# A change to a kernel

A Trainium2 kernel in raw Bass. Each change is traced through the code before it is run; then its result is given, and at the end why.

## The inputs

From the reference program:

~~~python
kernel_name = 'mk_prb_d1_jaxref_1024_081cb2'
def setup_inputs(seed: int = 0):
    np.random.seed(seed)
    _w = jnp.asarray
    def _L0_attn_setup():
        import jax, jax.numpy as jnp
        import numpy as np
        import math
        B, T, C = (2, 2048, 1024)
        H = 16
        D = C // H
        def alibi_slopes(n_heads):
            start = 2.0 ** (-2.0 ** (-(math.log2(n_heads) - 3)))
            return jnp.asarray([start * start ** i for i in range(n_heads)], dtype=jnp.float32)
        key = jax.random.key(seed)
        ks = jax.random.split(key, 6)
        x = jax.random.normal(ks[0], (B, T, C), dtype=jnp.float32)
        W_attn = jax.random.normal(ks[1], (C, 3 * C), dtype=jnp.float32) * 0.02
        b_attn = jnp.zeros((3 * C,), dtype=jnp.float32)
        W_proj = jax.random.normal(ks[2], (C, C), dtype=jnp.float32) * 0.02
        b_proj = jnp.zeros((C,), dtype=jnp.float32)
        temperature = jnp.ones((1,), dtype=jnp.float32) * 2.0
        return {'x': x, 'W_attn': W_attn, 'b_attn': b_attn, 'W_proj': W_proj, 'b_proj': b_proj, 'temperature': temperature}
    _L0_attn_in = _L0_attn_setup()
    def _L0_ffn_setup():
        import jax, jax.numpy as jnp
        import numpy as np
        DIM = 1024
        HIDDEN = 3072
        SCALE = 1.0 / 127.0
        def _dequant(w_int, dtype):
            return w_int.astype(dtype) * jnp.asarray(SCALE, dtype)
        key = jax.random.key(seed)
        k_x, k_g, k_u, k_d = jax.random.split(key, 4)
        x = jax.random.normal(k_x, (4, 2048, DIM), dtype=jnp.float32)
        w_gate = jax.random.randint(k_g, (HIDDEN, DIM), -127, 128, dtype=jnp.int32)
        w_up = jax.random.randint(k_u, (HIDDEN, DIM), -127, 128, dtype=jnp.int32)
        w_down = jax.random.randint(k_d, (DIM, HIDDEN), -127, 128, dtype=jnp.int32)
        return {'x': x, 'w_gate': w_gate, 'w_up': w_up, 'w_down': w_down}
    _L0_ffn_in = _L0_ffn_setup()
    _d = {
        "L0_attn_x": _L0_attn_in["x"],
        "L0_attn_W_attn": _L0_attn_in["W_attn"],
        "L0_attn_b_attn": _L0_attn_in["b_attn"],
        "L0_attn_W_proj": _L0_attn_in["W_proj"],
        "L0_attn_b_proj": _L0_attn_in["b_proj"],
        "L0_attn_temperature": _L0_attn_in["temperature"],
        "L0_ffn_w_gate": _L0_ffn_in["w_gate"],
        "L0_ffn_w_up": _L0_ffn_in["w_up"],
        "L0_ffn_w_down": _L0_ffn_in["w_down"],
    }
    _x0 = _d["L0_attn_x"]
    _d["L0_attn_x"] = jax.random.normal(jax.random.fold_in(jax.random.key(seed), 1), (8, 2048, 1024), dtype=_x0.dtype)
    del _x0
    return _d
~~~

## The kernel

This version passes the check below. Parts that the changes do not touch are left out, as marked.

~~~python
import contextlib
import math
import numpy as np
import ml_dtypes
import concourse.bass as bass
import concourse.mybir as mybir
from concourse.bass_utils import run_bass_kernel_spmd
from concourse.alu_op_type import AluOpType
F32 = mybir.dt.float32
BF16 = mybir.dt.bfloat16
I32 = mybir.dt.int32
AF = mybir.ActivationFunctionType
AX = mybir.AxisListType
BF = ml_dtypes.bfloat16
C = 1024
H = 16
HID = 3072
DC = C // 128
HCN = HID // 128
HCP = HCN // 2
NHP = H // 2
KS = 67
KT = 98
VW = 65
NPT = 8
LEAD = 24
NF_ATT = 88
SEMS = (
    "l_id", "l_const", "l_x0", "l_x1", "l_x2", "l_x3", "l_bv", "l_wva", "l_wvb", "l_wv1", "l_bp", "l_wq0", "l_wq1",
    "l_h00", "l_h01", "l_h02", "l_h03", "l_h10", "l_h11", "l_h12", "l_h13",
    "l_gu0", "l_gu1", "s_wd", "l_wd", "l_wp", "s_h0", "s_h1", "s_h2", "s_h3",
    "l_hb0", "l_hb1", "l_yt0", "l_yt1", "l_yt2", "l_yt3", "l_xr0", "l_xr1", "s_out0", "s_out1",
    "g_set", "g_th", "g_s", "g_xr",
    "v_t", "v_cbq", "v_st", "v_ag", "v_rs", "v_xn", "v_q", "v_mx", "v_mc", "v_rc", "v_y", "v_h", "v_out",
    "a_c", "a_sd", "a_xe", "a_v", "a_k", "a_m", "a_e", "a_th", "a_g", "a_b",
    "p_c", "p_xT", "p_v", "p_qk", "p_s", "p_m", "p_t", "p_av", "p_g", "p_u", "p_b", "p_d", "p_dl",
)
def score_groups():
    out = []
    for n in range(4 * H):
        b = n % 4
        for i in range(4):
            for c in range(b):
                out.append((n, i, c * 512, 512, c))
            out.append((n, i, b * 512, (i + 1) * 128, b))
    return out
def key_groups():
    out = []
    for n in range(4 * H):
        b = n % 4
        for kt in range(4 * b):
            out.append((n, [(kt, 0, 0, 512)]))
        out.append((n, [(4 * b, 0, 0, 512)]))
        out.append((n, [(4 * b + 1, 1, 0, 384), (4 * b + 3, 3, 384, 128)]))
        out.append((n, [(4 * b + 2, 2, 0, 256)]))
    return out
def attention_plan(sg, tg):
# ... lines 58 to 66 left out
    qk, qk_half, misc_free = 0, 0, 0
    av_from = 0
    n_yt = 0
    while n_yt < 4 * NHP:
        k = len(steps)
        S, T, A, M = [], None, [], None
# ... lines 73 to 81 left out
        if ready:
            T = t
# ... lines 84 to 96 left out
        if qk_half:
            M = ("qk", qk, 1)
            qk, qk_half = qk + 1, 0
            misc_free = k + 2
        elif k >= misc_free:
            if todo_m and (scum >= m_from[todo_m[0]][0] or s == len(sg)) and k >= m_from[todo_m[0]][1]:
                n = todo_m.pop(0)
                m_at[n] = k
                M = ("m", n, 0)
                misc_free = k + 2
            elif qk < 8 * (NHP - 1) and scum >= 68 * (qk // 8) + 24 + 5 * (qk % 8):
                M = ("qk", qk, 0)
                qk_half = 1
            elif todo_y and k >= y_at[todo_y[0]]:
                n = todo_y.pop(0)
                M = ("yt", n, 0)
# ... lines 113 to 115 left out
def build_program(T):
    NT = T // 128
    NTB = T // 512
    nc = bass.Bass("TRN2", target_bir_lowering=False)
    def din(name, shape, dt):
        return nc.dram_tensor(name, shape, dt, kind="ExternalInput").ap()
# ... lines 122 to 124 left out
    battn_qk = din("battn_qk", [128, 16], F32)
# ... lines 126 to 128 left out
    temp = din("temp", [1, 1], F32)
    wg_r = din("wg_r", [HCP, 128, 2048], I32)
    wu_r = din("wu_r", [HCP, 128, 2048], I32)
    wd_r = din("wd_r", [HCP, 128, 2048], I32)
    ident = din("ident", [128, 128], BF16)
    masks = din("masks", [128, 256], BF16)
    slopes = din("slopes", [H, 3, T], BF16)
    ones_f = din("ones_f", [1, 128], F32)
    out_d = nc.dram_tensor("out", [T, C], F32, kind="ExternalOutput").ap()
    h_sc = nc.dram_tensor("h_sc", [NTB, 128, HCN * 512], BF16, kind="Internal").ap()
    wd_sc = nc.dram_tensor("wd_sc", [HCP, 128, 2048], BF16, kind="Internal").ap()
    st = contextlib.ExitStack()
    with st:
        E = st.enter_context
        sem = {s: E(nc.semaphore(s)) for s in SEMS}
        def sb(stack, name, shape, dt):
            return stack.enter_context(nc.sbuf_tensor(name, shape, dt))
        ident_s = sb(st, "ident_s", [128, 128], BF16)
        mask_s = sb(st, "mask_s", [128, 256], BF16)
        onesf_s = sb(st, "onesf_s", [1, 128], F32)
        bqk_s = sb(st, "bqk_s", [128, 16], F32)
        bv_b = sb(st, "bv_b", [128, DC], BF16)
        temp_s = sb(st, "temp_s", [1, 1], F32)
        t8_s = sb(st, "t8_s", [1, 1], F32)
        c11_s = sb(st, "c11_s", [1, 1], F32)
        eps_s = sb(st, "eps_s", [128, 1], F32)
        cvec_s = sb(st, "cvec_s", [128, 1], F32)
        cbq_s = sb(st, "cbq_s", [128, 8], F32)
        nm = [sb(st, f"nm{i}", [128, 4 * KT], BF16) for i in range(2)]
        with contextlib.ExitStack() as s6:
            hb1 = sb(s6, "hb1", [128, HCN * 512], BF16)
        xnT = sb(st, "xnT", [128, DC * T], BF16)
        wgbuf = [sb(st, f"wgbuf{i}", [128, 2048], BF16) for i in range(2)]
        wubuf = [sb(st, f"wubuf{i}", [128, 2048], BF16) for i in range(2)]
        wpj_b = sb(st, "wpj_b", [128, DC * C], BF16)
# ... lines 164 to 166 left out
        YT = sb(st, "YT", [128, NHP * T], BF16)
# ... lines 168 to 199 left out
        with contextlib.ExitStack() as s4:
            ps_s = s4.enter_context(nc.psum_tensor("ps_s", [128, 1024], F32))
            ps_t = s4.enter_context(nc.psum_tensor("ps_t", [128, 1024], F32))
            ps_y = s4.enter_context(nc.psum_tensor("ps_y", [128, 512], F32))
            ps_m = s4.enter_context(nc.psum_tensor("ps_m", [128, 512], F32))
            ps_gu = s4.enter_context(nc.psum_tensor("ps_gu", [128, 1024], F32))
        with contextlib.ExitStack() as s5:
            ps_dn = s5.enter_context(nc.psum_tensor("ps_dn", [128, 2048], F32))
# ... lines 208 to 211 left out
        NU = 4 * H
# ... lines 213 to 215 left out
        NF = NTB * HCN
        def gu_of(f):
            return (f // 4, f % 4) if f < NF_ATT else (f // 8 * 2 + f % 2, f % 8 // 2)
        v_units = [(tt, 0) for tt in range(8)] + [(tt, 1) for tt in range(8)]
        v_units += [(tt, half) for tt in range(8, NT) for half in range(2)]
        FM = [NF_ATT * 16 * (k + 1) // len(steps) for k in range(len(steps))]
# ... lines 222 to 225 left out
        m_users = [("a_k", 4)]
        def m_free(n):
            return m_users[n]
        n_q, n_k = 4, 4
        for _, _, _, M in steps:
            if M is None:
                continue
            if M[0] == "m":
                m_users.append(("a_m", M[1] + 1))
            elif M[0] == "qk" and M[2]:
                if M[1] % 2:
                    n_k += 1
                    m_users.append(("a_k", n_k))
                else:
                    n_q += 1
                    m_users.append(("v_q", n_q))
        def pair_done(p):
            return T0[8 * (p + 1)]
        def units_ended(k, r):
            m0 = FM[k - 1] if k else 0
            return [f for f in range(NF_ATT) if m0 <= 16 * f + r < FM[k]]
        @block.sync
        def _(e):
            def shift(p, tc, k_not_q):
                par = p % 2
                if k_not_q:
                    e.wait_ge(sem["a_k"], 4 * p + tc + 1)
                else:
                    e.wait_ge(sem["v_q"], 4 * p + tc + 1)
                for j in range(2):
                    e.dma_start(out=(kx if k_not_q else qx)[par][j][0:64, tc * 512:(tc + 1) * 512],
                                in_=(kst if k_not_q else qst)[64 * j:64 * j + 64, tc * 512:(tc + 1) * 512]
                                ).then_inc(sem[f"l_h{par}{tc}"], 16)
            def pair_slopes(p):
                for j in range(2):
                    e.dma_start(out=kx[p % 2][j][64:67, :], in_=slopes[2 * p + j, :, :]).then_inc(
                        sem[f"l_h{p % 2}0"], 16)
            def store_h(f):
                hc, tb = gu_of(f)
                e.wait_ge(sem["v_h"], f + 1)
                e.dma_start(out=h_sc[tb, :, hc * 512:(hc + 1) * 512], in_=hst[f % 4][:, :]).then_inc(
                    sem[f"s_h{tb}"], 16)
            for i in range(NT):
                if i == 2:
                    e.wait_ge(sem["l_wva"], 16)
                if i == 8:
                    e.wait_ge(sem["l_wq0"], 16)
                if i >= 4:
                    e.wait_ge(sem["v_xn"], i - 3)
                e.dma_start(out=xstage[i % 4][:, :], in_=xin[i * 128:(i + 1) * 128, :]).then_inc(
                    sem[f"l_x{i % 4}"], 16)
            e.wait_ge(sem["g_set"], 7)
            pair_slopes(0)
            for tc in range(NTB):
                shift(0, tc, False)
                shift(0, tc, True)
            for k, (_, t, _, M) in enumerate(steps):
                if M is not None and M[0] == "qk" and M[2]:
                    p, u = M[1] // 8 + 1, M[1] % 8
                    if u == 0:
                        if p == 1:
                            e.wait_ge(sem["g_set"], 13)
                        else:
                            e.wait_ge(sem["p_t"], pair_done(p - 2))
# ... lines 290 to 294 left out
                    e.wait_ge(sem["v_y"], n + 1)
# ... lines 296 to 330 left out
        def _(e):
            def cast_qk(p):
                e.dma_start(out=wqk_b[p % 2][:, :], in_=wqk_r[p, :, :]).then_inc(sem[f"l_wq{p % 2}"], 16)
            def cast_gu(j):
                e.dma_start(out=wgbuf[j % 2][:, :], in_=wg_r[j, :, :]).then_inc(sem[f"l_gu{j % 2}"], 16)
                e.dma_start(out=wubuf[j % 2][:, :], in_=wu_r[j, :, :]).then_inc(sem[f"l_gu{j % 2}"], 16)
            e.dma_start(out=bv_b[:, :], in_=battn_v[:, :]).then_inc(sem["l_bv"], 16)
            def set_rows(q, k):
                for j in range(2):
                    e.wait_ge(sem["g_set"], k + 3 * j)
                    e.memset(qx[q][j][64:96, :].bitcast(I32), 0x3F803F80).then_inc(sem["g_set"], 1)
                    e.wait_ge(sem["g_set"], k + 3 * j + 1)
                    e.memset(kx[q][j][64:96, :].bitcast(I32), 0).then_inc(sem["g_set"], 1)
                    e.wait_ge(sem["g_set"], k + 3 * j + 2)
                    e.memset(kx[q][j][96:98, :].bitcast(I32), 0x3F803F80).then_inc(sem["g_set"], 1)
            e.memset(Vt.rearrange("p (g d) -> p g d", d=VW)[:, :, 64:65], 1.0).then_inc(sem["g_set"], 1)
            e.wait_ge(sem["l_x0"], 16)
            e.dma_start(out=wv_b[:, 0:2048], in_=wv_r[0, :, 0:2048]).then_inc(sem["l_wva"], 16)
            e.wait_ge(sem["l_x1"], 16)
            e.dma_start(out=wv_b[:, 2048:4096], in_=wv_r[0, :, 2048:4096]).then_inc(sem["l_wvb"], 16)
            e.wait_ge(sem["l_x2"], 32)
            cast_qk(0)
            e.wait_ge(sem["l_x3"], 32)
            e.dma_start(out=wv_b[:, 4096:6144], in_=wv_r[1, :, 0:2048]).then_inc(sem["l_wv1"], 16)
            e.wait_ge(sem["l_wq0"], 16)
            e.dma_start(out=wv_b[:, 6144:8192], in_=wv_r[1, :, 2048:4096]).then_inc(sem["l_wv1"], 16)
            set_rows(0, 1)
            e.wait_ge(sem["v_xn"], NT - 4)
            cast_gu(0)
            cast_qk(1)
            set_rows(1, 7)
            e.wait_ge(sem["g_set"], 13)
            def silu(f):
                e.wait_ge(sem["a_th"], f + 1)
                e.tensor_scalar(th_s[f % 2][:, :], th_s[f % 2][:, :], 1.0, 1.0, AluOpType.add,
                                AluOpType.mult).then_inc(sem["g_th"], 1)
                e.wait_ge(sem["g_th"], f + 1)
                e.wait_ge(sem["a_g"], f + 1)
                if f >= 2:
                    e.wait_ge(sem["v_h"], f - 1)
                e.tensor_tensor(gs_s[f % 2][:, :], th_s[f % 2][:, :], gh_s[f % 2][:, :],
                                AluOpType.mult).then_inc(sem["g_s"], 1)
            for f in range(NF):
                silu(f)
# ... lines 375 to 399 left out
                    e.wait_ge(sem["v_out"], 2 * (tt - 1))
# ... lines 401 to 403 left out
                    e.wait_ge(sem["a_b"], 2)
# ... lines 405 to 408 left out
        def _(e):
            def evac_q(p, tc):
                e.wait_ge(sem["p_qk"], 8 * p + 2 * tc + 1)
                if p:
                    e.wait_ge(sem[f"l_h{(p - 1) % 2}{tc}"], (96 if tc == 0 else 64) * ((p - 1) // 2 + 1))
                e.tensor_scalar(qst[:, tc * 512:(tc + 1) * 512], ps_m[:, :], cvec_s[:, :],
                                cbq_s[:, p:p + 1], AluOpType.mult, AluOpType.add).then_inc(sem["v_q"], 1)
            def gate_times_up(f):
                e.wait_ge(sem["g_s"], f + 1)
                e.wait_ge(sem["p_u"], f + 1)
                if f >= NF_ATT + 4:
                    e.wait_ge(sem[f"s_h{gu_of(f - 4)[1]}"], 16 * HCN)
                elif f >= 4:
                    e.wait_ge(sem[f"s_h{f % 4}"], 16 * (f // 4))
                e.scalar_tensor_tensor(hst[f % 4][:, :], ps_gu[:, 512:1024], 1.0 / 127.0, gs_s[f % 2][:, :],
                                       AluOpType.mult, AluOpType.mult).then_inc(sem["v_h"], 1)
            e.memset(eps_s[:, :], 1e-5)
            e.memset(nm[0][:, :], 0.0)
            e.memset(nm[1][:, :], 0.0).then_inc(sem["v_t"], 1)
            def statistics(i):
                b = i % 4
                e.wait_ge(sem[f"l_x{b}"], 16 * (i // 4 + 1))
                for k in range(2):
                    e.bn_stats(st6[b][:, 6 * k:6 * k + 6], xstage[b][:, k * 512:(k + 1) * 512]).then_inc(
                        sem["v_st"], 1)
                e.wait_ge(sem["v_st"], 2 * i + 2)
                e.bn_aggr(mv[b][:, :], st6[b][:, :]).then_inc(sem["v_ag"], 1)
            def normalise(i):
                b = i % 4
                e.wait_ge(sem["a_sd"], i + 1)
                e.reciprocal(rs[b][:, :], sd[b][:, :]).then_inc(sem["v_rs"], 1)
                e.wait_ge(sem["v_rs"], i + 1)
                e.wait_ge(sem["v_ag"], i + 1)
                if i >= 4:
                    e.wait_ge(sem["p_xT"], i - 3)
                e.tensor_scalar(xn_st[b][:, :], xstage[b][:, :], mv[b][:, 0:1], rs[b][:, :],
                                AluOpType.subtract, AluOpType.mult).then_inc(sem["v_xn"], 1)
            statistics(0)
            statistics(1)
            normalise(0)
            normalise(1)
            e.wait_ge(sem["l_const"], 16 * 4)
            e.tensor_scalar(t8_s[0:1, :], temp_s[0:1, :], 8.0, None, AluOpType.mult).then_inc(sem["v_t"], 1)
            e.wait_ge(sem["v_t"], 2)
            e.reciprocal(c11_s[0:1, :], t8_s[0:1, :]).then_inc(sem["v_t"], 1)
            statistics(2)
            normalise(2)
            statistics(3)
            normalise(3)
            for i in range(4, 8):
                statistics(i)
                normalise(i)
            e.wait_ge(sem["a_c"], 1)
            e.tensor_scalar(cbq_s[:, :], bqk_s[:, 0:8], cvec_s[:, :], None, AluOpType.mult).then_inc(
                sem["v_cbq"], 1)
            e.wait_ge(sem["v_cbq"], 1)
            evac_q(0, 0)
            evac_q(0, 1)
            statistics(8)
            normalise(8)
            statistics(9)
            for i in range(9, NT):
                if i + 1 < NT:
                    statistics(i + 1)
                normalise(i)
                if i == 13:
                    evac_q(0, 2)
            evac_q(0, NTB - 1)
            y_due = []
            n_qk = 4
            for k, (S, _, A, M) in enumerate(steps):
                for n in y_due:
# ... lines 481 to 483 left out
                    e.wait_ge(sem["p_av"], T0[n + 1])
                    e.reciprocal(rc[:, par * 4:par * 4 + 4].unsqueeze(2), y3[:, :, 64:65]).then_inc(
                        sem["v_rc"], 1)
                    e.wait_ge(sem["v_rc"], n + 1)
                    if p and j == 0:
                        e.wait_ge(sem[f"l_yt{b}"], 16 * p)
                    e.scalar_tensor_tensor(
                        ysb[b].rearrange("p (i d) -> p i d", d=128)[:, :, j * 64:j * 64 + 64],
                        y3[:, :, 0:64], 127.0,
                        rc[:, par * 4:par * 4 + 4].unsqueeze(2).broadcast_to([128, 4, 64]),
                        AluOpType.mult, AluOpType.mult).then_inc(sem["v_y"], 1)
                y_due = [tg[a][0] for a in A if T0[tg[a][0] + 1] == a + 1]
                for s in S:
# ... lines 497 to 499 left out
                    e.wait_ge(sem["p_s"], s + 1)
                    e.tensor_reduce(cm[:, c0:c0 + 1], ps_s[:, s % 2 * 512:s % 2 * 512 + w], AX.X,
                                    AluOpType.max, negate=True).then_inc(sem["v_mx"], 1)
                    if S0[n + 1] == s + 1:
                        c3 = cm[:, par * 16:par * 16 + 16].rearrange("p (i c) -> p i c", c=4)
                        f3 = nmf[:, par * 4:par * 4 + 4].unsqueeze(2)
                        n3 = nm[par].rearrange("p (i c) -> p i c", c=KT)
                        c = MC0[n]
                        e.wait_ge(sem["v_mx"], s + 1)
                        if n == 0:
                            e.wait_ge(sem["v_t"], 1)
                        if b:
                            e.tensor_reduce(f3, c3[:, :, 0:b + 1], AX.X, AluOpType.min).then_inc(
                                sem["v_mc"], 1)
                            src = f3
                            c += 1
                            e.wait_ge(sem["v_mc"], c)
                        else:
                            src = c3[:, :, 0:1]
                        if n >= 2:
                            e.wait_ge(sem["p_m"], n - 1)
                        e.tensor_copy(n3[:, :, 96:97], src).then_inc(sem["v_mc"], 1)
                        e.wait_ge(sem["v_mc"], c + 1)
                        e.tensor_tensor(n3[:, :, 97:98], src, n3[:, :, 96:97], AluOpType.subtract).then_inc(
                            sem["v_mc"], 1)
                if M is not None and M[0] == "qk" and M[2] and M[1] % 2 == 0:
                    evac_q(M[1] // 8 + 1, M[1] % 8 // 2)
                for f in units_ended(k, 15):
                    gate_times_up(f)
            for f in range(NF_ATT, NF):
                gate_times_up(f)
            for tt in range(NT):
                e.wait_ge(sem["g_xr"], tt + 1)
                if tt >= 2:
                    e.wait_ge(sem[f"s_out{tt % 2}"], 16 * (tt // 2))
                for half in range(2):
# ... lines 536 to 540 left out
                    e.scalar_tensor_tensor(outsb[tt % 2][:, half * 512:(half + 1) * 512],
                                           ps_dn[:, bk * 512:(bk + 1) * 512], 1.0 / 127.0,
                                           xres[tt % 2][:, half * 512:(half + 1) * 512],
                                           AluOpType.mult, AluOpType.add).then_inc(sem["v_out"], 1)
        @block.scalar
        def _(e):
            def evac_k(p, tc):
                e.wait_ge(sem["p_qk"], 8 * p + 2 * tc + 2)
                if p:
                    e.wait_ge(sem[f"l_h{(p - 1) % 2}{tc}"], (96 if tc == 0 else 64) * ((p - 1) // 2 + 1))
                e.activation(kst[:, tc * 512:(tc + 1) * 512], (ps_m if p else ps_y)[:, :], AF.Identity,
                             bias=bqk_s[:, 8 + p:9 + p]).then_inc(sem["a_k"], 1)
            def tanh_gate(f):
                e.wait_ge(sem["p_g"], f + 1)
                if f >= 2:
                    e.wait_ge(sem["g_s"], f - 1)
                e.activation(th_s[f % 2][:, :], ps_gu[:, 0:512], AF.Tanh, scale=0.5 / 127.0).then_inc(
                    sem["a_th"], 1)
                e.activation(gh_s[f % 2][:, :], ps_gu[:, 0:512], AF.Copy, scale=0.5 / 127.0).then_inc(
                    sem["a_g"], 1)
            e.dma_start(out=ident_s[:, :], in_=ident[:, :]).then_inc(sem["l_id"], 16)
            for dst, src in ((onesf_s[:, :], ones_f[:, :]), (temp_s[:, :], temp[:, :]),
                             (bqk_s[:, :], battn_qk[:, :]), (mask_s[:, :], masks[:, :])):
                e.dma_start(out=dst, in_=src).then_inc(sem["l_const"], 16)
            e.wait_ge(sem["v_t"], 1)
            e.activation(sd[3][:, :], eps_s[:, :], AF.Sqrt)
            V3 = Vt.rearrange("p (g d) -> p g d", d=VW)
            def deviation(i):
                e.wait_ge(sem["v_ag"], i + 1)
                e.activation(sd[i % 4][:, :], mv[i % 4][:, 1:2], AF.Sqrt, bias=eps_s[:, :]).then_inc(
                    sem["a_sd"], 1)
            def evac_x(i):
                e.wait_ge(sem["p_xT"], i + 1)
                e.activation(xT3[:, :, i * 128:(i + 1) * 128],
                             (ps_gu if i % 2 else ps_s).rearrange("p (d t) -> p d t", d=DC),
                             AF.Copy).then_inc(sem["a_xe"], 1)
            def evac_v(n0, n1):
                for n in range(n0, n1):
                    tt, half = v_units[n]
                    e.wait_ge(sem["p_v"], n + 1)
                    if n == 0:
                        e.wait_ge(sem["g_set"], 1)
                    e.activation(V3[:, tt * H + half * 8:tt * H + half * 8 + 8, 0:64],
                                 ps_t[:, n % 2 * 512:n % 2 * 512 + 512].rearrange("p (g d) -> p g d", d=64),
                                 AF.Copy).then_inc(sem["a_v"], 1)
            deviation(0)
            deviation(1)
# ... lines 588 to 594 left out
            evac_x(3)
            e.wait_ge(sem["p_c"], 1)
            e.activation(cvec_s[:, :], ps_m[:, 0:1], AF.Copy).then_inc(sem["a_c"], 1)
            for i in range(4, 8):
                deviation(i)
                evac_v(i - 2, i - 1)
                evac_x(i)
            evac_v(6, 8)
            evac_k(0, 0)
            evac_k(0, 1)
            evac_v(8, 10)
            deviation(8)
            evac_v(10, 11)
            evac_x(8)
            evac_v(11, 12)
            deviation(9)
            evac_v(12, 14)
            evac_x(9)
            evac_v(14, 16)
            for i in range(8, NT):
                if 9 <= i < NT - 1:
                    evac_x(i + 1)
                evac_v(2 * i, 2 * i + 1)
                if i + 2 < NT:
                    deviation(i + 2)
                evac_v(2 * i + 1, 2 * i + 2)
                if i == 12:
                    evac_k(0, 2)
            evac_k(0, NTB - 1)
            for k, (_, t, _, M) in enumerate(steps):
                if t is not None:
                    n, pieces = tg[t]
# ... lines 627 to 630 left out
                    e.activation(pt[t % NPT][:, 0:w], ps_t[:, t % 2 * 512:t % 2 * 512 + w], AF.Exp).then_inc(
                        sem["a_e"], 1)
                for f in units_ended(k, 7):
                    tanh_gate(f)
                if M is None:
                    continue
                if M[0] == "m":
                    n = M[1]
                    h, b = n // 4, n % 4
                    e.wait_ge(sem["p_m"], n + 1)
                    e.activation(qx[h // 2 % 2][h % 2][96:98, b * 512:(b + 1) * 512], ps_m[96:98, :],
                                 AF.Copy).then_inc(sem["a_m"], 1)
                elif M[0] == "qk" and M[2] and M[1] % 2:
                    evac_k(M[1] // 8 + 1, M[1] % 8 // 2)
            for f in range(NF_ATT, NF):
                tanh_gate(f)
            e.wait_ge(sem["v_h"], NF)
            for half in range(2):
                e.wait_ge(sem["p_b"], half + 1)
                e.activation(bias_b[:, half * 512:(half + 1) * 512], (ps_m if half else ps_y)[:, :],
                             AF.Copy).then_inc(sem["a_b"], 1)
            for tt in range(NT):
                if tt < NT - 1:
                    e.wait_ge(sem["v_out"], 2 * tt + 2)
                    e.dma_start(out=out_d[tt * 128:(tt + 1) * 128, :], in_=outsb[tt % 2][:, :]).then_inc(
                        sem[f"s_out{tt % 2}"], 16)
                    continue
                for half in range(2):
                    e.wait_ge(sem["v_out"], 2 * tt + half + 1)
                    e.dma_start(out=out_d[tt * 128:(tt + 1) * 128, half * 512:(half + 1) * 512],
                                in_=outsb[tt % 2][:, half * 512:(half + 1) * 512]).then_inc(
                                    sem[f"s_out{tt % 2}"], 16)
            e.wait_ge(sem["s_out0"], 16 * NT // 2)
            e.wait_ge(sem["s_out1"], 16 * (NT // 2 + 1))
        @block.tensor
        def _(e):
            def q_or_k(p, u, ps, dcs):
                f0 = (u % 2) * 128
                tc = u // 2
                for dc in dcs:
                    mm = e.matmul(ps[:, :], wqk_b[p % 2][:, f0 + dc * 256:f0 + dc * 256 + 128],
                                  xnT[:, dc * T + tc * 512:dc * T + (tc + 1) * 512],
                                  start=(dc == 0), stop=(dc == DC - 1))
                return mm
# ... lines 675 to 682 left out
                        e.wait_ge(sem["a_g"], f)
                    if r == 8 and f:
                        e.wait_ge(sem["v_h"], f)
# ... lines 686 to 694 left out
            def transpose_x(i):
                e.wait_ge(sem["v_xn"], i + 1)
                if i >= 2:
                    e.wait_ge(sem["a_xe"], i - 1)
                for dc in range(DC):
                    mm = e.matmul((ps_gu if i % 2 else ps_s)[:, dc * 128:dc * 128 + 128],
                                  xn_st[i % 4][:, dc * 128:(dc + 1) * 128], ident_s[:, :],
                                  start=(dc % 4 == 0), stop=(dc % 4 == 3))
                mm.then_inc(sem["p_xT"], 1)
            def values(n0, n1):
                for n in range(n0, n1):
                    tt, half = v_units[n]
                    e.wait_ge(sem["a_xe"], tt + 1)
                    if n >= 2:
                        e.wait_ge(sem["a_v"], n - 1)
                    for dc in range(DC):
                        if n == 0 and dc == 0:
                            e.wait_ge(sem["l_wva"], 16)
                        if n == 0 and dc == 4:
                            e.wait_ge(sem["l_wvb"], 16)
                        mm = e.matmul(ps_t[:, n % 2 * 512:n % 2 * 512 + 512],
                                      xnT[:, dc * T + tt * 128:dc * T + (tt + 1) * 128],
                                      wv_b[:, half * 4096 + dc * 512:half * 4096 + dc * 512 + 512],
                                      start=(dc == 0), stop=(dc == DC - 1))
                    mm.then_inc(sem["p_v"], 1)
            def first_qk(tc):
                e.wait_ge(sem["a_xe"], 4 * tc + 4)
                if tc == 0:
                    e.wait_ge(sem["l_wq0"], 16)
                    e.wait_ge(sem["a_c"], 1)
                else:
                    e.wait_ge(sem["v_q"], tc)
                    e.wait_ge(sem["a_k"], tc)
                q_or_k(0, 2 * tc, ps_m, range(DC)).then_inc(sem["p_qk"], 1)
                q_or_k(0, 2 * tc + 1, ps_y, range(DC)).then_inc(sem["p_qk"], 1)
            e.wait_ge(sem["l_id"], 16)
            transpose_x(0)
            transpose_x(1)
            values(0, 2)
            transpose_x(2)
            transpose_x(3)
            e.wait_ge(sem["v_t"], 3)
            e.wait_ge(sem["l_const"], 16 * 4)
            e.matmul(ps_m[:, 0:1], onesf_s[0:1, :], c11_s[0:1, :], start=True, stop=True).then_inc(
                sem["p_c"], 1)
            for i in range(4, 8):
                values(i - 2, i - 1)
                transpose_x(i)
            values(6, 8)
            first_qk(0)
            first_qk(1)
            e.wait_ge(sem["l_wv1"], 32)
            values(8, 11)
            transpose_x(8)
            values(11, 14)
            transpose_x(9)
            values(14, 16)
            for i in range(8, NT):
                if 9 <= i < NT - 1:
                    transpose_x(i + 1)
                values(2 * i, 2 * i + 2)
                if i == 11 or i == 15:
                    first_qk(i // 4)
            e.wait_ge(sem["v_q"], NTB)
            e.wait_ge(sem["a_k"], NTB)
            e.wait_ge(sem["a_v"], 2 * NT)
            e.wait_ge(sem["g_set"], 7)
            n_m = 0
            for k, (S, t, A, M) in enumerate(steps):
                m0 = FM[k - 1] if k else 0
                mid = m0 + (FM[k] - m0 + 1) // 2
                if t is not None:
                    n, pieces = tg[t]
                    h, b = n // 4, n % 4
                    q_, k_ = qx[h // 2 % 2][h % 2], kx[h // 2 % 2][h % 2]
                    c0 = t % 2 * 512
                    if t >= 2:
                        e.wait_ge(sem["a_e"], t - 1)
                    if T0[n] == t:
                        e.wait_ge(sem["a_m"], n + 1)
                    for x, (kt, i0, off, w) in enumerate(pieces):
                        last = x == len(pieces) - 1
                        diag = kt >= 4 * b
                        mm = e.matmul(ps_t[:, c0 + off:c0 + off + w], k_[0:KT, kt * 128:(kt + 1) * 128],
                                      q_[0:KT, b * 512 + i0 * 128:(b + 1) * 512],
                                      start=(x == 0), stop=(last and not diag))
                        if diag:
                            mm = e.matmul(ps_t[:, c0 + off:c0 + off + 128], ident_s[:, :], mask_s[:, 128:256],
                                          start=False, stop=last)
                    mm.then_inc(sem["p_t"], 1)
                gate_up(m0, mid)
                for s in S:
# ... lines 787 to 791 left out
                    if s >= 2:
                        e.wait_ge(sem["v_mx"], s - 1)
                    if S0[n] == s and h % 2 == 0:
                        e.wait_ge(sem[f"l_h{par}{b}"], (96 if b == 0 else 64) * (h // 4 + 1))
                    diag = c0 == b * 512
                    mm = e.matmul(ps_s[:, r0:r0 + w], q_[0:KS, b * 512 + i * 128:b * 512 + (i + 1) * 128],
# ... lines 798 to 803 left out
                for a in A:
                    n, pieces = tg[a]
                    h = n // 4
                    e.wait_ge(sem["a_e"], a + 1)
                    if T0[n] == a and n:
                        e.wait_ge(sem["v_y"], n)
                    for x, (kt, i0, off, w) in enumerate(pieces):
                        for i in range(i0, 4):
                            c0 = off + (i - i0) * 128
                            mm = e.matmul(ps_y[:, i * VW:(i + 1) * VW], pt[a % NPT][:, c0:c0 + 128],
                                          Vt[:, (kt * H + h) * VW:(kt * H + h + 1) * VW],
                                          start=(T0[n] == a and x == 0 and i == i0),
                                          stop=(T0[n + 1] == a + 1 and i == 3))
                    mm.then_inc(sem["p_av"], 1)
                if M is None or M[0] == "yt":
                    continue
                if not (M[0] == "qk" and M[2]):
                    e.wait_ge(sem[m_free(n_m)[0]], m_free(n_m)[1])
                if M[0] == "m":
                    n = M[1]
                    e.wait_ge(sem["v_mc"], MC0[n + 1])
                    for i in range(4):
                        mm = e.matmul(ps_m[0:KT, i * 128:(i + 1) * 128], nm[n % 2][:, i * KT:(i + 1) * KT],
                                      ident_s[:, :], start=(i == 0), stop=(i == 3))
                    mm.then_inc(sem["p_m"], 1)
                    n_m += 1
                elif M[2] == 0:
                    if M[1] % 8 == 0:
                        p = M[1] // 8 + 1
                        e.wait_ge(sem[f"l_wq{p % 2}"], 16 * (p // 2 + 1))
                    q_or_k(M[1] // 8 + 1, M[1] % 8, ps_m, range(0, 4))
                else:
                    q_or_k(M[1] // 8 + 1, M[1] % 8, ps_m, range(4, 8)).then_inc(sem["p_qk"], 1)
                    n_m += 1
            gate_up(NF_ATT * 16, NF * 16)
# ... lines 839 to 851 left out
            e.wait_ge(sem["v_mx"], len(sg))
            e.wait_ge(sem["a_e"], len(tg))
# ... lines 854 to 866 left out
            for tt in range(NT):
                tb, ts = divmod(tt, 4)
                if tt >= 2:
                    e.wait_ge(sem["v_out"], 2 * (tt - 1))
                if tt == NT - 1:
                    for kind in range(DC + HCN):
                        mm = out_part(tt, kind, 0, kind == DC + HCN - 1)
                    mm.then_inc(sem["p_dl"], 1)
                    for kind in range(DC + HCN):
                        mm = out_part(tt, kind, 1, kind == DC + HCN - 1)
                    mm.then_inc(sem["p_d"], 1)
                    continue
                for kind in range(DC + HCN):
# ... lines 880 to 883 left out
                    for half in range(2):
                        mm = out_part(tt, kind, half, kind == DC + HCN - 1)
                mm.then_inc(sem["p_d"], 1)
    return nc
def _consts(T):
    start = 2.0 ** (-(2.0 ** -(math.log2(H) - 3)))
    slopes = np.array([start * start ** i for i in range(H)], dtype=np.float32)
    rest = slopes.astype(np.float64)[:, None] * np.arange(T, dtype=np.float64)[None, :]
    parts = []
    for _ in range(3):
        parts.append(rest.astype(np.float32).astype(BF))
        rest = rest - parts[-1].astype(np.float64)
    i = np.arange(128)
    masks = np.zeros((128, 256), dtype=np.float32)
    masks[:, 0:128][i[None, :] > i[:, None]] = -1e38
    masks[:, 128:256][i[:, None] > i[None, :]] = -1e38
    return {
        "ident": np.eye(128, dtype=BF),
        "masks": masks.astype(BF),
        "slopes": np.ascontiguousarray(np.stack(parts, axis=1)),
        "ones_f": np.ones((1, 128), dtype=np.float32),
    }
def make_inputs(xb, W_attn, b_attn, W_proj, b_proj, temperature, wg, wu, wd, T):
    con = _consts(T)
    wgr = np.ascontiguousarray(
        wg.reshape(HCP, 2, 128, DC, 128).transpose(0, 4, 1, 3, 2).reshape(HCP, 128, 2048))
# ... lines 910 to 930 left out
def kernel(L0_attn_x, L0_attn_W_attn, L0_attn_b_attn, L0_attn_W_proj,
           L0_attn_b_proj, L0_attn_temperature, L0_ffn_w_gate, L0_ffn_w_up,
           L0_ffn_w_down):
    T = int(L0_attn_x.shape[1])
# ... lines 935 to 949 left out
~~~

## The check

Each version is built for the chip and then run in the instruction-level simulator with its race detector on. The run must end, and the outputs must be finite and agree with the reference within bounds. A version can fail by a data race, a semaphore race, a deadlock, NaN or inf, wrong values, a read of memory that it has not written, or a refusal by the build. The simulator fills memory that was never written with NaN and refuses most reads of bytes that still belong to an earlier tile.

## Change 1, to the kernel above

~~~diff
--- before.py
+++ after.py
@@ -20,7 +20,7 @@
 HCP = HCN // 2
 NHP = H // 2
 KS = 67
-KT = 98
+KT = 104
 VW = 65
 NPT = 8
 LEAD = 24
@@ -31,8 +31,8 @@
     "l_gu0", "l_gu1", "s_wd", "l_wd", "l_wp", "s_h0", "s_h1", "s_h2", "s_h3",
     "l_hb0", "l_hb1", "l_yt0", "l_yt1", "l_yt2", "l_yt3", "l_xr0", "l_xr1", "s_out0", "s_out1",
     "g_set", "g_th", "g_s", "g_xr",
-    "v_t", "v_cbq", "v_st", "v_ag", "v_rs", "v_xn", "v_q", "v_mx", "v_mc", "v_rc", "v_y", "v_h", "v_out",
-    "a_c", "a_sd", "a_xe", "a_v", "a_k", "a_m", "a_e", "a_th", "a_g", "a_b",
+    "v_t", "v_cbq", "v_st", "v_ag", "v_rs", "v_xn", "v_q", "v_mx", "v_mc", "v_m", "v_rc", "v_y", "v_h", "v_out",
+    "a_c", "a_sd", "a_xe", "a_v", "a_k", "a_e", "a_th", "a_g", "a_b",
     "p_c", "p_xT", "p_v", "p_qk", "p_s", "p_m", "p_t", "p_av", "p_g", "p_u", "p_b", "p_d", "p_dl",
 )
 def score_groups():
@@ -132,6 +132,7 @@
     wd_r = din("wd_r", [HCP, 128, 2048], I32)
     ident = din("ident", [128, 128], BF16)
     masks = din("masks", [128, 256], BF16)
+    tiles = din("tiles", [8, 512], BF16)
     slopes = din("slopes", [H, 3, T], BF16)
     ones_f = din("ones_f", [1, 128], F32)
     out_d = nc.dram_tensor("out", [T, C], F32, kind="ExternalOutput").ap()
@@ -145,6 +146,7 @@
             return stack.enter_context(nc.sbuf_tensor(name, shape, dt))
         ident_s = sb(st, "ident_s", [128, 128], BF16)
         mask_s = sb(st, "mask_s", [128, 256], BF16)
+        tile_s = sb(st, "tile_s", [128, 512], BF16)
         onesf_s = sb(st, "onesf_s", [1, 128], F32)
         bqk_s = sb(st, "bqk_s", [128, 16], F32)
         bv_b = sb(st, "bv_b", [128, DC], BF16)
@@ -154,7 +156,7 @@
         eps_s = sb(st, "eps_s", [128, 1], F32)
         cvec_s = sb(st, "cvec_s", [128, 1], F32)
         cbq_s = sb(st, "cbq_s", [128, 8], F32)
-        nm = [sb(st, f"nm{i}", [128, 4 * KT], BF16) for i in range(2)]
+        nm = [sb(st, f"nm{i}", [128, KT], BF16) for i in range(2)]
         with contextlib.ExitStack() as s6:
             hb1 = sb(s6, "hb1", [128, HCN * 512], BF16)
         xnT = sb(st, "xnT", [128, DC * T], BF16)
@@ -231,7 +233,7 @@
             if M is None:
                 continue
             if M[0] == "m":
-                m_users.append(("a_m", M[1] + 1))
+                m_users.append(("v_m", M[1] + 1))
             elif M[0] == "qk" and M[2]:
                 if M[1] % 2:
                     n_k += 1
@@ -266,10 +268,8 @@
                 e.dma_start(out=h_sc[tb, :, hc * 512:(hc + 1) * 512], in_=hst[f % 4][:, :]).then_inc(
                     sem[f"s_h{tb}"], 16)
             for i in range(NT):
-                if i == 2:
+                if i == 3:
                     e.wait_ge(sem["l_wva"], 16)
-                if i == 8:
-                    e.wait_ge(sem["l_wq0"], 16)
                 if i >= 4:
                     e.wait_ge(sem["v_xn"], i - 3)
                 e.dma_start(out=xstage[i % 4][:, :], in_=xin[i * 128:(i + 1) * 128, :]).then_inc(
@@ -342,17 +342,16 @@
                     e.wait_ge(sem["g_set"], k + 3 * j + 1)
                     e.memset(kx[q][j][64:96, :].bitcast(I32), 0).then_inc(sem["g_set"], 1)
                     e.wait_ge(sem["g_set"], k + 3 * j + 2)
-                    e.memset(kx[q][j][96:98, :].bitcast(I32), 0x3F803F80).then_inc(sem["g_set"], 1)
+                    e.memset(kx[q][j][96:KT, :].bitcast(I32), 0x3F803F80).then_inc(sem["g_set"], 1)
             e.memset(Vt.rearrange("p (g d) -> p g d", d=VW)[:, :, 64:65], 1.0).then_inc(sem["g_set"], 1)
             e.wait_ge(sem["l_x0"], 16)
             e.dma_start(out=wv_b[:, 0:2048], in_=wv_r[0, :, 0:2048]).then_inc(sem["l_wva"], 16)
             e.wait_ge(sem["l_x1"], 16)
             e.dma_start(out=wv_b[:, 2048:4096], in_=wv_r[0, :, 2048:4096]).then_inc(sem["l_wvb"], 16)
-            e.wait_ge(sem["l_x2"], 32)
+            e.wait_ge(sem["l_wvb"], 16)
             cast_qk(0)
-            e.wait_ge(sem["l_x3"], 32)
+            e.wait_ge(sem["l_wq0"], 16)
             e.dma_start(out=wv_b[:, 4096:6144], in_=wv_r[1, :, 0:2048]).then_inc(sem["l_wv1"], 16)
-            e.wait_ge(sem["l_wq0"], 16)
             e.dma_start(out=wv_b[:, 6144:8192], in_=wv_r[1, :, 2048:4096]).then_inc(sem["l_wv1"], 16)
             set_rows(0, 1)
             e.wait_ge(sem["v_xn"], NT - 4)
@@ -454,23 +453,19 @@
             statistics(2)
             normalise(2)
             statistics(3)
-            normalise(3)
-            for i in range(4, 8):
-                statistics(i)
-                normalise(i)
-            e.wait_ge(sem["a_c"], 1)
-            e.tensor_scalar(cbq_s[:, :], bqk_s[:, 0:8], cvec_s[:, :], None, AluOpType.mult).then_inc(
-                sem["v_cbq"], 1)
-            e.wait_ge(sem["v_cbq"], 1)
-            evac_q(0, 0)
-            evac_q(0, 1)
-            statistics(8)
-            normalise(8)
-            statistics(9)
-            for i in range(9, NT):
+            for i in range(3, NT):
                 if i + 1 < NT:
                     statistics(i + 1)
                 normalise(i)
+                if i == 5:
+                    e.wait_ge(sem["a_c"], 1)
+                    e.tensor_scalar(cbq_s[:, :], bqk_s[:, 0:8], cvec_s[:, :], None, AluOpType.mult).then_inc(
+                        sem["v_cbq"], 1)
+                    e.wait_ge(sem["v_cbq"], 1)
+                if i == 6:
+                    evac_q(0, 0)
+                if i == 8:
+                    evac_q(0, 1)
                 if i == 13:
                     evac_q(0, 2)
             evac_q(0, NTB - 1)
@@ -503,7 +498,7 @@
                     if S0[n + 1] == s + 1:
                         c3 = cm[:, par * 16:par * 16 + 16].rearrange("p (i c) -> p i c", c=4)
                         f3 = nmf[:, par * 4:par * 4 + 4].unsqueeze(2)
-                        n3 = nm[par].rearrange("p (i c) -> p i c", c=KT)
+                        n3 = nm[par][:, 96:KT].rearrange("p (i c) -> p i c", c=2)
                         c = MC0[n]
                         e.wait_ge(sem["v_mx"], s + 1)
                         if n == 0:
@@ -518,12 +513,21 @@
                             src = c3[:, :, 0:1]
                         if n >= 2:
                             e.wait_ge(sem["p_m"], n - 1)
-                        e.tensor_copy(n3[:, :, 96:97], src).then_inc(sem["v_mc"], 1)
+                        e.tensor_copy(n3[:, :, 0:1], src).then_inc(sem["v_mc"], 1)
                         e.wait_ge(sem["v_mc"], c + 1)
-                        e.tensor_tensor(n3[:, :, 97:98], src, n3[:, :, 96:97], AluOpType.subtract).then_inc(
+                        e.tensor_tensor(n3[:, :, 1:2], src, n3[:, :, 0:1], AluOpType.subtract).then_inc(
                             sem["v_mc"], 1)
                 if M is not None and M[0] == "qk" and M[2] and M[1] % 2 == 0:
                     evac_q(M[1] // 8 + 1, M[1] % 8 // 2)
+                if M is not None and M[0] == "m":
+                    n = M[1]
+                    h, b = n // 4, n % 4
+                    e.wait_ge(sem["p_m"], n + 1)
+                    e.tensor_tensor(
+                        qx[h // 2 % 2][h % 2][96:KT, b * 512:(b + 1) * 512].rearrange("p (i q) -> p i q", i=4),
+                        ps_m[96:KT, 0:128].unsqueeze(1).broadcast_to([8, 4, 128]),
+                        tile_s[96:KT, :].rearrange("p (i q) -> p i q", i=4), AluOpType.mult).then_inc(
+                            sem["v_m"], 1)
                 for f in units_ended(k, 15):
                     gate_times_up(f)
             for f in range(NF_ATT, NF):
@@ -560,7 +564,8 @@
                     sem["a_g"], 1)
             e.dma_start(out=ident_s[:, :], in_=ident[:, :]).then_inc(sem["l_id"], 16)
             for dst, src in ((onesf_s[:, :], ones_f[:, :]), (temp_s[:, :], temp[:, :]),
-                             (bqk_s[:, :], battn_qk[:, :]), (mask_s[:, :], masks[:, :])):
+                             (bqk_s[:, :], battn_qk[:, :]), (mask_s[:, :], masks[:, :]),
+                             (tile_s[96:KT, :], tiles[:, :])):
                 e.dma_start(out=dst, in_=src).then_inc(sem["l_const"], 16)
             e.wait_ge(sem["v_t"], 1)
             e.activation(sd[3][:, :], eps_s[:, :], AF.Sqrt)
@@ -598,26 +603,28 @@
             for i in range(4, 8):
                 deviation(i)
                 evac_v(i - 2, i - 1)
+                if i == 6:
+                    evac_k(0, 0)
                 evac_x(i)
-            evac_v(6, 8)
-            evac_k(0, 0)
+            evac_v(6, 7)
+            deviation(8)
+            evac_v(7, 8)
             evac_k(0, 1)
-            evac_v(8, 10)
-            deviation(8)
-            evac_v(10, 11)
+            evac_v(8, 9)
+            deviation(9)
+            evac_v(9, 11)
             evac_x(8)
-            evac_v(11, 12)
-            deviation(9)
-            evac_v(12, 14)
+            evac_v(11, 13)
+            deviation(10)
+            evac_v(13, 14)
             evac_x(9)
             evac_v(14, 16)
             for i in range(8, NT):
-                if 9 <= i < NT - 1:
-                    evac_x(i + 1)
-                evac_v(2 * i, 2 * i + 1)
+                if i + 3 < NT:
+                    deviation(i + 3)
                 if i + 2 < NT:
-                    deviation(i + 2)
-                evac_v(2 * i + 1, 2 * i + 2)
+                    evac_x(i + 2)
+                evac_v(2 * i, 2 * i + 2)
                 if i == 12:
                     evac_k(0, 2)
             evac_k(0, NTB - 1)
@@ -634,13 +641,7 @@
                     tanh_gate(f)
                 if M is None:
                     continue
-                if M[0] == "m":
-                    n = M[1]
-                    h, b = n // 4, n % 4
-                    e.wait_ge(sem["p_m"], n + 1)
-                    e.activation(qx[h // 2 % 2][h % 2][96:98, b * 512:(b + 1) * 512], ps_m[96:98, :],
-                                 AF.Copy).then_inc(sem["a_m"], 1)
-                elif M[0] == "qk" and M[2] and M[1] % 2:
+                if M[0] == "qk" and M[2] and M[1] % 2:
                     evac_k(M[1] // 8 + 1, M[1] % 8 // 2)
             for f in range(NF_ATT, NF):
                 tanh_gate(f)
@@ -739,9 +740,10 @@
                 sem["p_c"], 1)
             for i in range(4, 8):
                 values(i - 2, i - 1)
+                if i == 6:
+                    first_qk(0)
                 transpose_x(i)
             values(6, 8)
-            first_qk(0)
             first_qk(1)
             e.wait_ge(sem["l_wv1"], 32)
             values(8, 11)
@@ -750,8 +752,8 @@
             transpose_x(9)
             values(14, 16)
             for i in range(8, NT):
-                if 9 <= i < NT - 1:
-                    transpose_x(i + 1)
+                if i + 2 < NT:
+                    transpose_x(i + 2)
                 values(2 * i, 2 * i + 2)
                 if i == 11 or i == 15:
                     first_qk(i // 4)
@@ -771,7 +773,7 @@
                     if t >= 2:
                         e.wait_ge(sem["a_e"], t - 1)
                     if T0[n] == t:
-                        e.wait_ge(sem["a_m"], n + 1)
+                        e.wait_ge(sem["v_m"], n + 1)
                     for x, (kt, i0, off, w) in enumerate(pieces):
                         last = x == len(pieces) - 1
                         diag = kt >= 4 * b
@@ -822,10 +824,8 @@
                 if M[0] == "m":
                     n = M[1]
                     e.wait_ge(sem["v_mc"], MC0[n + 1])
-                    for i in range(4):
-                        mm = e.matmul(ps_m[0:KT, i * 128:(i + 1) * 128], nm[n % 2][:, i * KT:(i + 1) * KT],
-                                      ident_s[:, :], start=(i == 0), stop=(i == 3))
-                    mm.then_inc(sem["p_m"], 1)
+                    e.matmul(ps_m[0:KT, 0:128], nm[n % 2][:, :], ident_s[:, :], start=True,
+                             stop=True).then_inc(sem["p_m"], 1)
                     n_m += 1
                 elif M[2] == 0:
                     if M[1] % 8 == 0:
@@ -893,6 +893,7 @@
     for _ in range(3):
         parts.append(rest.astype(np.float32).astype(BF))
         rest = rest - parts[-1].astype(np.float64)
+    tiles = np.repeat(np.repeat(np.eye(4, dtype=np.float32), 2, axis=0), 128, axis=1)
     i = np.arange(128)
     masks = np.zeros((128, 256), dtype=np.float32)
     masks[:, 0:128][i[None, :] > i[:, None]] = -1e38
@@ -900,6 +901,7 @@
     return {
         "ident": np.eye(128, dtype=BF),
         "masks": masks.astype(BF),
+        "tiles": tiles.astype(BF),
         "slopes": np.ascontiguousarray(np.stack(parts, axis=1)),
         "ones_f": np.ones((1, 128), dtype=np.float32),
     }
~~~

### Trace

1. The diff, hunk by hunk.
 - `KT` goes 98 → 104. This changes the rows of `qx`/`kx` used by the T matmuls and the width of `nm`.
 - `SEMS`: `a_m` leaves and `v_m` comes in.
 - New input `tiles` [8, 512] bf16 and new SBUF `tile_s` [128, 512] bf16. `nm` shrinks from [128, 4*KT] to [128, KT].
 - `m_users` now names `v_m`.
 - sync: the `l_wva` wait moves from i==2 to i==3, and the `l_wq0` wait at i==8 goes.
 - gpsimd: the third memset covers `kx` rows 96:104. Weight DMAs are chained on `l_wvb` and `l_wq0` instead of `l_x2`, `l_x3`.
 - vector: the prologue is reordered, with `evac_q(0,0)` at i==6 and `evac_q(0,1)` at i==8. The `nm` view has 8 columns, and a new `tensor_tensor` writes `qx[96:KT]`.
 - scalar: a fifth DMA on `l_const`, a reordered prologue, and the "m" activation removed.
 - tensor: `first_qk(0)` moves into i==6, transposes run two ahead, the T wait is on `v_m`, and one matmul replaces four for "m".
 - host: `tiles` is added to `_consts`.

2. Arithmetic of the new stabiliser. `nm` columns 96..103 hold (i, c): hi at 96+2i, lo at 97+2i. The matmul `ps_m[0:KT, 0:128]` against `ident_s` puts column 96+2i+c on partition 96+2i+c. `np.repeat(np.repeat(np.eye(4), 2, axis=0), 128, axis=1)` makes row 2i+c equal to one exactly in columns 128i..128i+127. After the multiply, `qx` row 96+2i+c holds the value only in query block i. The `kx` rows 96:104 are bf16 ones (0x3F80 twice per I32), so block i receives hi+lo from its own two rows and zero from the other six. Columns 0..95 of `nm` stay zero from the memset. The values are right.

3. Legality of the new vector operation. It has one PSUM input (`ps_m`), one SBUF input and an SBUF output, all starting at partition 96. The Trainium skill's PSUM page allows a Vector instruction at most one PSUM tensor input, so the pair is allowed. `ps_m[96:KT,0:128].unsqueeze(1).broadcast_to([8, 4, 128])` matches the [8, 4, 128] views. The allocations of `qx` and `kx` are in left-out lines. SBUF: `tile_s` adds 1024 bytes per partition, while the two `nm` shrink from 784 to 208 each, saving 1152. The total falls.

4. Does the reordered prologue close a cycle? First trips: DVE i=3 runs `statistics(4)` then `normalise(3)`, and PE takes `transpose_x(3)` and the `p_c` matmul, then ACT raises `a_c`. At i==5 DVE waits for `a_c`, after `normalise(5)`, which needs only `p_xT` 2. At i==6 DVE waits for `p_qk` 1; PE reaches `first_qk(0)` after `values(4, 5)`, needing `a_xe` 4, `l_wq0` and `a_c`, none of which depends on that evacuation. ACT's `evac_k(0,0)` then meets `p_qk` 2.
 Middle: `deviation(8)` needs `v_ag` 9, from `statistics(8)` at DVE i=7, issued before `normalise(7)`. `evac_q(0,1)` at i==8 needs `p_qk` 3 from `first_qk(1)`, which needs `a_xe` 8, `v_q` 1 and `a_k` 1. `deviation(10)` needs `statistics(10)` at DVE i=9, past `evac_q(0,1)`; PE has supplied that by then.
 Late: ACT i=12 runs `deviation(15)`, needing `statistics(15)` at DVE i=14, which follows `evac_q(0,2)`. That waits for `p_qk` 5 from PE i=11, whose `values(22, 24)` need `a_v` 22, reached at ACT i=10. No cycle is found.

5. Weight loads. `l_wva` waits for `l_x0` 16, raised by x load 0, and sync stops only at i==3, so loads 0..2 are out by then. `l_wvb` needs `l_x1` 16. Then `cast_qk(0)` follows `l_wvb`, and the `l_wv1` pair follows `l_wq0`. PE waits `l_wv1` at 32, the full count of two DMAs. These close.

6. The "m" handover. On ACT the removed block carried one wait, `p_m` n+1; the DVE block carries the same. `m_users` says `("v_m", M[1] + 1)`, so the next user of `ps_m` waits for the DVE read, and T waits `v_m` n+1 before reading `qx`. On DVE the neighbours are `evac_q` before and `gate_times_up` after, on other buffers. PE's M in step k needs `v_mc` `MC0[n+1]`, raised by DVE score work ahead of the new block. The choice of step for "m" is in `attention_plan`, partly left out.

7. Who writes `tile_s` before the first read? ACT issues `(tile_s[96:KT, :], tiles[:, :])` as the fifth DMA of the loop, each with `.then_inc(sem["l_const"], 16)`. The total is now 5 × 16 = 80. The printed waits are:
 - DVE, before `t8_s`: `e.wait_ge(sem["l_const"], 16 * 4)`, outside every hunk.
 - PE, before the `p_c` matmul: `e.wait_ge(sem["l_const"], 16 * 4)`, also outside every hunk.
 Before the change, 64 was the whole total, so the wait meant that all four had landed. Now 64 is short of the total by one DMA.

8. Can other increments meet the 64? All five DMAs are issued back to back from ACT with no wait between them, onto the same semaphore. The Trainium skill's DMA page says completion is not FIFO per issuing engine, and that when several DMAs in flight share a semaphore a threshold can be passed by a later DMA's increments before an earlier one has landed. It also says an HWDGE DMA using k < 16 engines gets its remaining 16 − k written at once. `temp_s` [1,1] has k = 1, so 15 of its 16 come without data; `tile_s` with 8 partitions has k of at most 8, so at least 8 come early. The 64 can therefore be reached with `temp_s`, `onesf_s`, `bqk_s` or `mask_s` unfinished and `tile_s` counted in its place. The DVE read `temp_s[0:1, :]` after this wait is not ordered behind the temp load.

9. Could a different wait cover the fifth DMA? The old total was 64, so a left-out, unchanged wait for 80 would have hung the passing version. None of the hunks adds one. Even if the queue completed in order, 64 would be the first four and `tile_s` would have no wait at all before the new `tensor_tensor`; the PE waits reaching DVE through `p_m` carry only the same 64. So the fault stands on either reading: an ambiguous wait, or an unordered read of `tile_s`.

10. Other semaphores with several DMAs: `l_wv1` is awaited at 32, and `l_h` at multiples of 96 or 64, both full counts. Only `l_const` is now awaited below its issued total.

11. Weighing. The arithmetic, the operand rules and the prologue order hold. The wait on `l_const` for 64 of 80 is met first, early in the DVE prologue, long before the first read of `tile_s`, and on every schedule the fifth increment is unordered with it. The expected report is a semaphore race at that wait; the unordered `tile_s` read would come later as a data race.

Verdict before the run: it fails with a semaphore race (chance of passing: 4 in 100).

### Result

The version failed with a semaphore race.

~~~text
SemaphoreRace: DVE (I-1346) waits for semaphore $101 l_const >= 64, which can be met by Activation (I-4181) (incremented it to 16), Activation (I-4182) (incremented it to 32), Activation (I-4183) (incremented it to 48), Activation (I-4184) (incremented it to 64) and also by Activation (I-4182) (incremented it to 32), Activation (I-4183) (incremented it to 48), Activation (I-4184) (incremented it to 64), Activation (I-4185) (incremented it to 80): on hardware the wait may pass after either.
~~~

## Trying a fix

Steps 7, 8 and 10 found this: I-4181 to I-4185 are the five ACT loads on `l_const`, and I-1346 is the DVE wait for 64. In the patch both printed waits, on DVE and on PE, ask for the full 80, which also orders `tile_s`.

~~~diff
--- before.py
+++ after.py
@@ -447,5 +447,5 @@
             normalise(0)
             normalise(1)
-            e.wait_ge(sem["l_const"], 16 * 4)
+            e.wait_ge(sem["l_const"], 16 * 5)
             e.tensor_scalar(t8_s[0:1, :], temp_s[0:1, :], 8.0, None, AluOpType.mult).then_inc(sem["v_t"], 1)
             e.wait_ge(sem["v_t"], 2)
@@ -736,5 +736,5 @@
             transpose_x(3)
             e.wait_ge(sem["v_t"], 3)
-            e.wait_ge(sem["l_const"], 16 * 4)
+            e.wait_ge(sem["l_const"], 16 * 5)
             e.matmul(ps_m[:, 0:1], onesf_s[0:1, :], c11_s[0:1, :], start=True, stop=True).then_inc(
                 sem["p_c"], 1)
~~~

With 80 as both the total and the count awaited, only all five completions can meet either wait. The DVE wait also stands before every read of `tile_s`. All five DMAs are issued by ACT before its first wait, so no deadlock is added. The remaining risk is a second fault hidden behind this early one, in the reordered prologue or in the new `v_m` handover; the printed waits there appear to close. Chance of passing: 88 in 100.

The patched version passed the check.

The run confirms that both waits at 80 pass the whole check; the patched version was not run on a chip. The patch cures the fault and keeps all of the change. No run tested the PE edit alone: PE first waits for `v_t` 3, which DVE raises after its own wait for 80, so the run does not show that PE has to ask for 80 too. What it gives up: the `t8_s` work now waits for the `tile_s` load, which it does not read.

## Why change 1 failed

A wait on a semaphore that several loads in flight share proves that all have landed only when it asks for their full total. Before the change 64 was that total, so the unchanged `16 * 4` protected the constants on both engines.

A chip could be harmed too. By the Trainium skill's DMA page, completion is not FIFO per issuing engine. DVE could then read a stale `temp_s`. This was not run.

The trace in hindsight. The verdict before the run was right. Steps 7 and 8 decided it.

Step 10 is false in "Only `l_const` is now awaited below its issued total". `l_x0` gets four loads, 64 in all, and gpsimd waits for it at 16; there, load 4 is issued only after `v_xn` 1, so load 0 has landed. What marks `l_const` is that its five loads are issued with no wait between them.

The second fault of step 9, the unordered read of `tile_s`, is absent from the patched version. Its pass also settles the prologue order and operand doubts of steps 3 and 4 for the simulator. Step 6 leaned on the partly unseen `attention_plan`.

Two smaller statements are also false. In step 4, `normalise(5)` does not need "only `p_xT` 2": it also waits for `a_sd` 6, which ACT raises in `deviation(5)`, after `a_c`, so no cycle follows. In step 6, `evac_q` is not "on other buffers": it reads `ps_m`, as the new block does, though one step holds only one of the two.

To carry over. When a change adds a DMA to a group that shares one semaphore with no wait between the issues, recount the total and check every wait on that semaphore: a threshold that used to mean all of them may now be met while any one of them is unfinished.
